# A change to a kernel

A Trainium2 kernel in Tile. Each change is traced through the code before it is run; then its result is given, and at the end why.

## The inputs

From the reference program:

~~~python
kernel_name = 'mk_perceiver_d1_seqx_r2_412ca3'
~~~

The reference program's inputs, by name, type and shape:

~~~text
x: float32 [16, 64, 512]
ctx_1024: float32 [16, 512, 512]
mask_BxS2_bf1: bool [16, 512]
L0_xattn_g_x: float32 [512]
L0_xattn_b_x: float32 [512]
L0_xattn_g_l: float32 [512]
L0_xattn_b_l: float32 [512]
L0_xattn_w_q: float32 [512, 512]
L0_xattn_w_kv: float32 [512, 1024]
L0_xattn_w_out: float32 [512, 512]
L0_xattn_g_o: float32 [512]
L0_xattn_b_o: float32 [512]
L0_attn_Wq: float32 [512, 512]
L0_attn_Wk: float32 [512, 512]
L0_attn_Wv: float32 [512, 512]
L0_attn_Wo: float32 [512, 512]
L0_attn_lambda_q1: float32 [32]
L0_attn_lambda_k1: float32 [32]
L0_attn_lambda_q2: float32 [32]
L0_attn_lambda_k2: float32 [32]
L0_attn_ln_w: float32 [64]
L0_attn_ln_b: float32 [64]
L0_ffn_w_gate: float32 [1408, 512]
L0_ffn_w_up: float32 [1408, 512]
L0_ffn_w_down: float32 [512, 1408]
~~~

## The kernel

This version passes the check below. Parts that the changes do not touch are left out, as marked.

~~~python
import math
from contextlib import ExitStack
import concourse.bass as bass
import concourse.tile as tile
from concourse import mybir
from concourse.masks import make_identity
from concourse._compat import with_exitstack
F32 = mybir.dt.float32
F32R = mybir.dt.float32r
U32 = mybir.dt.uint32
U8 = mybir.dt.uint8
AF = mybir.ActivationFunctionType
ALU = mybir.AluOpType
AX = mybir.AxisListType
PSUM = bass.MemoryType.PSUM
DRAM = bass.MemoryType.DRAM
P = 128
D = 512
KC = D // P
B = 16
S = 64
N = 512
NJ = N // P
NT = B * S // P
FF = 1408
BLK = 16
CHUNKS = [(at, min(D, FF - at)) for at in range(0, FF, D)]
MASKED = 3.0e38
BIG = 3.4e38
LN_EPS = 1e-5
RMS_EPS = 1e-8
HEAD_DIM = 32
LAMBDA_INIT = 0.8 - 0.6 * math.exp(-0.3 * 12)
MAGIC = 1.5 * 2.0**22
SHADE = 2.0**-21
def f32(t):
    return t.bitcast(F32)
class Common:
    def __init__(self, ctx, tc):
        nc = tc.nc
        self.tc, self.nc = tc, nc
        const = ctx.enter_context(tc.tile_pool(name="const", bufs=1))
        self.const = const
        self.ident = const.tile([P, P], F32, tag="ident", name="ident")
        make_identity(nc, self.ident)
        self.mhalf = const.tile([P, 8], F32, tag="mhalf", name="mhalf")
        nc.gpsimd.memset(self.mhalf, -0.5)
        self.mmagic = const.tile([P, 1], F32, tag="mmagic", name="mmagic")
        nc.gpsimd.memset(self.mmagic, -MAGIC)
        self.masked = const.tile([P, 1], F32, tag="masked", name="masked")
        nc.gpsimd.memset(self.masked, -MASKED)
        self.rsw, self.rsT = (const.tile([P, 32], F32, tag=n, name=n) for n in ("rsw", "rsT"))
        nc.gpsimd.memset(self.rsw, 0.0)
        self.x_mv = const.tile([P, NT, 3], F32, tag="x_mv", name="x_mv")
        self.x = [const.tile([P, D], F32, tag=f"x{t}", name=f"x{t}") for t in range(NT)]
        self.small = ctx.enter_context(tc.tile_pool(name="small", bufs=4))
        self.slots = ctx.enter_context(tc.tile_pool(name="slots", bufs=1))
        self.ps_mm = ctx.enter_context(tc.tile_pool(name="ps_mm", bufs=3, space=PSUM))
        self.ps_sim = ctx.enter_context(tc.tile_pool(name="ps_sim", bufs=2, space=PSUM))
        self.ps_av = ctx.enter_context(tc.tile_pool(name="ps_av", bufs=1, space=PSUM))
    def in_order(self):
        last = {}
        for ins in self.nc.cur_bb.bb.instructions:
            if ins.engine in last:
                self.tc.add_manual_dep(
                    ins,
                    last[ins.engine],
                    mybir.DependencyInfo(mybir.DependencyClass.NoSync, mybir.DependencyReason.DATA),
                    reason="in_order",
                )
            last[ins.engine] = ins.name
    def slot(self, n, name, dt=F32R, shape=(P, KC, D)):
        return self.slots.tile(list(shape), dt, tag=f"s{n}", name=name)
    def mm(self, name):
        return self.ps_mm.tile([P, D], F32, tag="mm", name=name)
    def tr(self, name):
        return self.ps_mm.tile([P, D], F32, tag="mm", name=name)
    def two(self, name):
        return self.ps_sim.tile([P, 2, D], F32, tag="sim", name=name)
    def product(self, *args, **kwargs):
        for _ in self.terms(*args, **kwargs):
            pass
    def terms(self, ps, parts, ks, start=True, stop=True):
        terms = [(0, 2), (0, 3), (1, 2)]
        n, last = 0, len(terms) * len(ks) - 1
        for i, j in terms:
            for k in ks:
                p = parts(k)
                self.nc.tensor.matmul(
                    ps, lhsT=p[i], rhs=p[j], start=start and n == 0, stop=stop and n == last
                )
                n += 1
            yield
    def split(self, hi, lo, src, by=None):
        self.nc.scalar.copy(hi, src)
        (by or self.nc.vector).tensor_tensor(lo, src, f32(hi), ALU.subtract)
    def rstd(self, var, n, eps, scale, name):
        nc = self.nc
        r = self.small.tile([P, n], F32, tag=f"rstd{n}", name=f"rstd_{name}")
        nc.gpsimd.tensor_scalar(r, var, scale, eps, ALU.mult, ALU.add)
        nc.gpsimd.tensor_tensor(r, r, self.mhalf[:, :n], ALU.pow)
        return r
    def moments(self, src, name, out=None):
        nc = self.nc
        st = self.small.tile([P, 6], F32, tag="st", name=f"st_{name}")
        mv = out if out is not None else self.small.tile([P, 2], F32, tag="mv", name=f"mv_{name}")
        nc.vector.bn_stats(st, src)
        nc.vector.bn_aggr(mv, st)
        r = mv[:, 1:2]
        nc.gpsimd.tensor_scalar(r, r, 1.0, LN_EPS, ALU.mult, ALU.add)
        nc.gpsimd.tensor_tensor(r, r, self.mhalf[:, :1], ALU.pow)
        return mv
    def normalize(self, dst, src, name, mv=None):
        mv = self.moments(src, name) if mv is None else mv
        self.nc.vector.tensor_scalar(dst, src, mv[:, 0:1], mv[:, 1:2], ALU.subtract, ALU.mult)
    def shift(self, src, name, mv):
        self.moments(src, name, mv[:, :2])
        self.nc.gpsimd.tensor_scalar(
            mv[:, 2:3], mv[:, 0:1], mv[:, 1:2], -1.0, ALU.mult, ALU.mult
        )
    def shifted(self, dst, src, mv):
        self.nc.scalar.activation(dst, src, AF.Identity, bias=mv[:, 2:3], scale=mv[:, 1:2])
    def transpose_chunks(self, pt, src, n):
        for c in range(n):
            self.nc.tensor.transpose(
                pt[:, c * P : (c + 1) * P], src[:, c * P : (c + 1) * P], self.ident
            )
    def fp4(self, *args, **kwargs):
        for _ in self.fp4_steps(*args, **kwargs):
            pass
    def fp4_steps(self, pool, w, n, name, first=None, second=None, tag="q_e"):
# ... lines 132 to 134 left out
        def blocks(t):
            return t.rearrange("p (n b) -> p n b", b=BLK)
        def spread(t):
            return t.unsqueeze(2).to_broadcast([P, nb, BLK])
        m = self.small.tile([P, nb], F32, tag="q_m", name=f"qm_{name}")
        s = self.small.tile([P, nb], F32, tag="q_s", name=f"qs_{name}")
        e = pool.tile([P, n], F32, tag=tag, name=f"qe_{name}")
        nc.vector.tensor_reduce(m, blocks(w), AX.X, ALU.max, apply_absolute_value=True)
        nc.vector.tensor_scalar(s, m, 1.0 / 6.0, 1e-12, ALU.mult, ALU.max)
        nc.vector.tensor_scalar(m, s, 1.0 + SHADE, None, ALU.mult)
        nc.vector.reciprocal(m, m)
        yield True
        first.tensor_tensor(blocks(w), blocks(w), spread(m), ALU.mult)
        yield True
        nc.vector.tensor_scalar(
            e.bitcast(U32), w.bitcast(U32), 0x7F800000, None, ALU.bitwise_and
        )
        nc.scalar.activation(e, e, AF.Relu, bias=self.mmagic, scale=MAGIC)
        yield True
        nc.vector.scalar_tensor_tensor(w, e, MAGIC, w, ALU.add, ALU.add)
        nc.vector.scalar_tensor_tensor(w, w, MAGIC, e, ALU.subtract, ALU.subtract)
        yield True
        second.tensor_tensor(blocks(w), blocks(w), spread(s), ALU.mult)
        yield True
GB = 4
GT = GB // 2
class Scratch:
    def __init__(self, ctx, tc):
        pool = ctx.enter_context(tc.tile_pool(name="scratch", bufs=1, space=DRAM))
        def dram(name, shape):
            return pool.tile(shape, F32, tag=name, name=name)
# ... lines 166 to 169 left out
        self.gu = {
            (w, c): dram(f"{w}_d{c}", [P, 2, KC, n])
            for w in ("g", "u")
            for c, (_, n) in enumerate(CHUNKS)
        }
        self.dn = [dram(f"d_d{c}", [P, 2, n // P, D]) for c, (_, n) in enumerate(CHUNKS)]
class Quantise:
    EVERY = 4
    def __init__(self, cm, sc, i):
        self.cm, self.sc = cm, sc
        self.jobs = []
        for c, (at, n) in enumerate(CHUNKS):
            for w, name in (("g", "w_gate"), ("u", "w_up")):
                self.jobs += [(w, c, k, i[name][k * P : (k + 1) * P, at : at + n]) for k in range(KC)]
        for c, (at, n) in enumerate(CHUNKS):
            self.jobs += [
                ("d", c, k, i["w_down"][at + k * P : at + (k + 1) * P, :]) for k in range(n // P)
            ]
        self.jobs.reverse()
        self.clock, self.active = 0, []
    def home(self, w1, w2):
        self.w1, self.w2 = w1, w2
    def tick(self, new=True):
        if new and self.jobs and self.clock % self.EVERY == 0:
            self.active.append(self.piece(*self.jobs.pop()))
        self.clock += 1
        self.active = [job for job in self.active if next(job, None)]
    def finish(self, all=False):
        while self.active or (all and self.jobs):
            self.tick(all)
    def piece(self, which, c, k, src):
        cm, nc = self.cm, self.cm.nc
        name, n = f"{which}_{c}_{k}", src.shape[1]
        w = self.w2.tile([P, D], F32, tag="tri", bufs=3, name=f"qw_{name}")[:, :n]
        nc.sync.dma_start(w, src)
        yield True
        yield True
        yield from cm.fp4_steps(self.w1, w, n, name, True, True)
        hl = self.w1.tile([P, 2, D], F32R, tag="q_hl", name=f"qhl_{name}")[:, :, :n]
        hi, lo = hl[:, 0, :], hl[:, 1, :]
        nc.vector.transpose(f32(lo), w)
        nc.scalar.copy(hi, f32(lo))
        yield True
        nc.vector.tensor_tensor(lo, f32(lo), f32(hi), ALU.subtract)
        yield True
        dst = self.sc.dn[c] if which == "d" else self.sc.gu[which, c]
        nc.sync.dma_start(dst[:, :, k, :], f32(hl))
class Context:
    def __init__(self, cm, sc, i):
        self.cm, self.sc, self.i = cm, sc, i
        self.nat, self.mv, self.rs, self.row, self.done = {}, {}, {}, {}, {}
        self.raw = None
    def load(self, b):
        if b < B:
            self.nat[b] = self.cm.slot(11, f"nat_{b}", F32)
            self.cm.nc.sync.dma_start(self.nat[b], self.i["ctx"][b].rearrange("(j p) d -> p j d", p=P))
            self.mv[b] = self.cm.small.tile([P, NJ, 2], F32, tag="cmv", name=f"cmv_{b}")
    def stats(self, b, j):
        if b < B:
            nc = self.cm.nc
            st = self.cm.small.tile([P, 6], F32, tag="st", name=f"cst_{b}_{j}")
            nc.vector.bn_stats(st, self.nat[b][:, j, :])
            nc.vector.bn_aggr(self.mv[b][:, j, :], st)
    def spread(self, b):
        if b >= B:
            return
        cm, nc, mv = self.cm, self.cm.nc, self.mv.pop(b)
        self.nat.pop(b)
        rs = self.rs[b] = cm.small.tile([P, NJ], F32, tag="rs", name=f"rs_{b}")
        nc.gpsimd.tensor_scalar(rs, mv[:, :, 1], 1.0, LN_EPS, ALU.mult, ALU.add)
        nc.gpsimd.tensor_tensor(rs, rs, cm.mhalf[:, :NJ], ALU.pow)
        nc.gpsimd.tensor_copy(cm.rsw[:, :NJ], rs)
    def flat(self, b):
        if b < B:
            cm, nc = self.cm, self.cm.nc
            nc.vector.transpose(cm.rsT, cm.rsw)
            rows = self.sc.rs[b].rearrange("o (j q n) -> q (o j) n", j=NJ, n=32)
            for q in range(P // 32):
                nc.sync.dma_start(rows[q], cm.rsT[q * 32 : q * 32 + NJ, :])
    def every(self, b):
        if b < B:
            self.row[b] = self.cm.slots.tile([P, N], F32, tag="row", bufs=2, name=f"row_{b}")
            self.cm.nc.sync.dma_start(self.row[b], self.sc.rs[b].to_broadcast([P, N]))
    def fetch(self, b, c):
        if b < B:
            if self.raw is None:
                self.raw = self.cm.slot(10, "raw", F32)
            self.cm.nc.sync.dma_start(self.raw[:, c, :], self.i["ctxT"][b][c * P : (c + 1) * P, :])
    def high(self, b, c):
        if b < B:
            if c == 0:
                self.done[b] = tuple(
                    self.cm.slot(6 + 2 * (b % 2) + h, f"x{h}_{b}") for h in range(2)
                )
            self.cm.nc.scalar.copy(self.done[b][0][:, c, :], self.raw[:, c, :])
    def low(self, b, c):
        if b < B:
            hi, lo = (t[:, c, :] for t in self.done[b])
            by = (self.cm.nc.vector, self.cm.nc.gpsimd)[c % 2]
            by.tensor_tensor(lo, self.raw[:, c, :], f32(hi), ALU.subtract)
class CrossWeights:
    NAMES = ("g_l", "b_l", "b_x", "g_x")
    def __init__(self, cm, i):
        self.cm, self.i = cm, i
        self.vec = cm.const.tile([P, len(self.NAMES) * KC], F32, tag="vec", name="vec")
        self.gl, self.bl, self.bx, self.gx = (
            self.vec[:, n * KC : (n + 1) * KC] for n in range(len(self.NAMES))
        )
        self.bq, self.bv = (cm.const.tile([P, KC], F32, tag=n, name=n) for n in ("bq", "bv"))
    def load(self, pool):
        self.rows = pool.tile([len(self.NAMES) * KC, P], F32, tag="vec", name="vec_rows")
        for n, name in enumerate(self.NAMES):
            self.cm.nc.sync.dma_start(
                self.rows[n * KC : (n + 1) * KC, :], self.i[name].rearrange("(c p) -> c p", p=P)
            )
    def turn(self):
        cm, nc = self.cm, self.cm.nc
        n = len(self.NAMES) * KC
        pt = cm.tr("vec_t")[:, :n]
        nc.tensor.transpose(pt, self.rows, cm.ident[:n, :n])
        nc.scalar.copy(self.vec, pt)
        nc.gpsimd.tensor_tensor(self.bl, self.bl, self.bx, ALU.subtract)
class SelfConstants:
    def __init__(self, cm, i):
        self.cm, self.i = cm, i
        nc, const = cm.nc, cm.const
        self.cos = const.tile([P, HEAD_DIM], F32, tag="cos", name="cos")
        self.sin = const.tile([P, HEAD_DIM], F32, tag="sin", name="sin")
        self.neglam = const.tile([P, 1], F32, tag="neglam", name="neglam")
        self.lnwb = const.tile([P, 2], F32, tag="lnwb", name="lnwb")
    def load(self):
        cm, nc, i = self.cm, self.cm.nc, self.i
        nc.sync.dma_start(self.cos, i["cos"])
        nc.sync.dma_start(self.sin, i["sin"])
        self.lv = cm.const.tile([P, 4, HEAD_DIM], F32, tag="lv", name="lv")
        for n, name in enumerate(("lq1", "lq2", "lk1", "lk2")):
            nc.sync.dma_start(self.lv[:, n, :], i[name].partition_broadcast(P))
    def work(self):
        cm, nc, lv = self.cm, self.cm.nc, self.lv
        nc.vector.tensor_tensor(lv[:, :2, :], lv[:, :2, :], lv[:, 2:, :], ALU.mult)
        dots = cm.const.tile([P, 2], F32, tag="dots", name="dots")
        nc.vector.tensor_reduce(dots, lv[:, :2, :], AX.X, ALU.add)
        nc.scalar.activation(dots, dots, AF.Exp)
        nc.vector.tensor_tensor(self.neglam, dots[:, 1:2], dots[:, 0:1], ALU.subtract)
        nc.vector.tensor_scalar(self.neglam, self.neglam, -LAMBDA_INIT, None, ALU.add)
    def load_norm(self, pool):
        self.rows = pool.tile([2, P], F32, tag="lnwb", name="lnwb_rows")
        for n, name in enumerate(("ln_w", "ln_b")):
            for h in range(2):
                self.cm.nc.sync.dma_start(
                    self.rows[n : n + 1, h * S : (h + 1) * S],
                    self.i[name].rearrange("(o p) -> o p", o=1),
                )
    def turn_norm(self):
        cm, nc = self.cm, self.cm.nc
        pt = cm.ps_av.tile([P, D], F32, tag="av", name="lnwb_t")[:, :2]
        nc.tensor.transpose(pt, self.rows, cm.ident[:2, :2])
        nc.vector.tensor_scalar(self.lnwb, pt, 1.0 - LAMBDA_INIT, None, ALU.mult)
def latents(tc, cm, sc, i, cw, cx, sa):
    with ExitStack() as ctx:
        _latents(ctx, tc, cm, sc, i, cw, cx, sa)
def _latents(ctx, tc, cm, sc, i, cw, cx, sa):
    nc = tc.nc
    pool = ctx.enter_context(tc.tile_pool(name="l_1", bufs=1, reuse_waits="tile"))
    groups = [range(g * GT, (g + 1) * GT) for g in range(NT // GT)]
    ones = pool.tile([P, P], F32, tag="ones", name="ones")
    nc.gpsimd.memset(ones, 1.0 / D)
    w_q = cm.slot(4, "wqh"), cm.slot(5, "wql")
    w_k = tuple(pool.tile([P, KC, D], F32R, tag=f"wk{h}", name=f"wk{h}") for h in "hl")
# ... lines 339 to 342 left out
    raws, lns, rows, zs, mvs, sums = {}, {}, {}, {}, {}, {}
    def load(*tiles):
        for p in tiles:
            nc.sync.dma_start(cm.x[p], i["x"][p * P : (p + 1) * P, :])
    def weight(name, *ks):
        for k in ks:
            raws[name, k] = pool.tile([P, D], F32, tag="raw", bufs=9, name=f"raw_{name}_{k}")
            nc.sync.dma_start(raws[name, k], source[name][k * P : (k + 1) * P, :])
    def high(name, w, k):
        nc.scalar.copy(w[0][:, k, :], raws[name, k])
    def low(name, w, k, by=None):
        by = by or (nc.vector, nc.gpsimd)[k % 2]
        by.tensor_tensor(w[1][:, k, :], raws[name, k], f32(w[0][:, k, :]), ALU.subtract)
    def split(name, w, *ks):
        for k in ks:
            high(name, w, k)
            low(name, w, k)
    def moments(p):
        st = cm.small.tile([P, 6], F32, tag="st", name=f"st_l_{p}")
        mv = mvs[p] = cm.small.tile([P, 2], F32, tag="mv", name=f"mv_l_{p}")
        nc.vector.bn_stats(st, cm.x[p])
        nc.vector.bn_aggr(mv, st)
        r = mv[:, 1:2]
        nc.gpsimd.tensor_scalar(r, r, 1.0 + LN_EPS, LN_EPS * LN_EPS, ALU.mult, ALU.add)
        nc.gpsimd.tensor_tensor(r, r, cm.mhalf[:, :1], ALU.pow)
    def norm(p):
        zs[p] = pool.tile([P, D], F32, tag="lz", bufs=2, name=f"lz_{p}")
        cm.normalize(zs[p], cm.x[p], f"l_{p}", mvs.pop(p))
    def turn(p):
        g, n = divmod(p, GT)
        if n == 0:
            lns[g] = tuple(
                pool.tile([P, KC, GT * P], F32R, tag=f"ln{h}", bufs=2, name=f"ln{h}_{g}") for h in "hl"
            )
        pt = cm.tr(f"lt_{p}")
        cm.transpose_chunks(pt, zs.pop(p), KC)
        ln = pool.tile([P, KC, P], F32, tag="ln", bufs=2, name=f"ln_{p}")
        for k in range(KC):
            src, scale, bias = pt[:, k * P : (k + 1) * P], cw.gl[:, k : k + 1], cw.bl[:, k : k + 1]
            if p == 1:
                nc.vector.tensor_scalar(ln[:, k, :], src, scale, bias, ALU.mult, ALU.add)
            else:
                nc.scalar.activation(ln[:, k, :], src, AF.Identity, bias=bias, scale=scale)
        rows[p] = ln
    def upper(*tiles):
        for p in tiles:
            g, n = divmod(p, GT)
            nc.vector.tensor_copy(lns[g][0][:, :, n * P : (n + 1) * P], rows[p])
    def lower(*tiles):
        for p in tiles:
            g, n = divmod(p, GT)
            hi, lo = (t[:, :, n * P : (n + 1) * P] for t in lns[g])
            nc.vector.tensor_tensor(lo, rows.pop(p), f32(hi), ALU.subtract)
    def bias(name, k):
        if k == 0:
            sums["b", name] = pool.tile([P, D], F32, tag="ws", name=f"ws_b{name}")
            nc.vector.tensor_scalar(sums["b", name], raws[name, 0], cw.bx[:, :1], None, ALU.mult)
        else:
            acc = sums["b", name]
            nc.vector.scalar_tensor_tensor(
                acc, raws[name, k], cw.bx[:, k : k + 1], acc, ALU.mult, ALU.add
            )
    def bias_sum(name, out, factor):
        ps = cm.ps_av.tile([P, D], F32, tag="av", name=f"b{name}")[:, :KC]
        acc = sums.pop(("b", name))
        for m in range(KC):
            nc.tensor.matmul(
                ps[:, m : m + 1],
                lhsT=acc[:, m * P : (m + 1) * P],
                rhs=ones[:, :1],
                start=True,
                stop=True,
            )
        nc.vector.tensor_scalar(out, ps, D * factor, None, ALU.mult)
    def scale(name, *ks):
        for k in ks:
            nc.scalar.mul(raws[name, k], raws[name, k], cw.gx[:, k : k + 1])
    def add(name, k):
        if k == 1:
            sums[name] = pool.tile([P, D], F32, tag="ws", name=f"ws_{name}")
            nc.gpsimd.tensor_tensor(sums[name], raws[name, 0], raws[name, 1], ALU.add)
        else:
            nc.gpsimd.tensor_tensor(sums[name], sums[name], raws[name, k], ALU.add)
    def mean(name):
        sums[name, "ps"] = cm.ps_av.tile([P, D], F32, tag="av", name=f"mean_{name}")
        nc.tensor.matmul(sums[name, "ps"], lhsT=ones, rhs=sums[name], start=True, stop=True)
    def centre(name, k):
        nc.vector.tensor_tensor(raws[name, k], raws[name, k], sums[name, "ps"], ALU.subtract)
    todo = {}
    def during(n, do, *args):
        todo.setdefault(n, []).append((do, args))
    done = 0
    def then():
        nonlocal done
        for do, args in todo.pop(done, ()):
            do(*args)
        done += 1
    def heads(g, what, w, dst, scale, bias=None):
        hi, lo = lns[g]
        st = pool.tile([P, KC, GT * P], F32, tag=f"{what}st", name=f"{what}st_{g}")
        def take(m, ps):
            if bias is None:
                nc.scalar.copy(st[:, m, :], ps)
            else:
                nc.scalar.activation(
                    st[:, m, :], ps, AF.Identity, bias=bias[:, m : m + 1], scale=scale
                )
# ... lines 450 to 452 left out
        for m in range(KC):
            cols = slice(m * P, (m + 1) * P)
            ps = cm.mm(f"l{what}_{g}_{m}")[:, : GT * P]
            terms = cm.terms(
                ps,
                lambda k, cols=cols: (w[0][:, k, cols], w[1][:, k, cols], hi[:, k, :], lo[:, k, :]),
                range(KC),
            )
# ... lines 461 to 472 left out
        for at, done, _ in ready:
            take(at, done)
        nc.sync.dma_start(dst[g], st)
    def values(g):
        hi, lo = lns[g]
        for n, p in enumerate(groups[g]):
            rows = slice(n * P, (n + 1) * P)
            ps = cm.mm(f"lv_{p}")
            cm.product(
                ps,
                lambda k: (hi[:, k, rows], lo[:, k, rows], w_v[0][:, k, :], w_v[1][:, k, :]),
                range(KC),
            )
            vst = pool.tile([P, D], F32, tag="vst", bufs=2, name=f"vst_{p}")
            then()
            nc.scalar.copy(vst, ps)
            nc.sync.dma_start(sc.v[p], vst)
    load(0, 1)
# ... lines 491 to 556 left out
    during(39, cx.spread, 1)
    for g, _ in enumerate(groups):
        heads(g, "k", w_k, sc.k, 1.0)
        heads(g, "q", w_q, sc.q, S**-0.5, cw.bq)
# ... lines 561 to 567 left out
def cross_attention(tc, cm, sc, i, cw, cx, w1, w2, att, quant):
# ... lines 569 to 573 left out
    for e in range(2):
        t = w2.tile([P, S + N + S + KC * S], F32, tag=f"fx{e}", name=f"mask{e}")
# ... lines 576 to 579 left out
    for name in ("g_o", "b_o"):
        rows_o[name] = w2.tile([P, D], F32, tag=name, name=name)
        nc.gpsimd.dma_start(rows_o[name], i[name].partition_broadcast(P))
    def columns_of(r):
        first = S * (1 - r)
        return slice(first, first + N + S), slice(S - first, S - first + N)
    state = {}
    half = (N + S) // 2
    def begin(b):
        if b >= B:
            return
        p, e = divmod(b, 2)
        g, n = divmod(b, GB)
        mine = slice(n * S, (n + 1) * S)
        mu = w1.tile([P, N], U8, tag="mu", name=f"mu_{b}")
        nc.sync.dma_start(mu, i["mask"][b : b + 1, :].to_broadcast([P, N]))
        with nc.allow_non_contiguous_dma(reason="the latents of a batch"):
            nc.sync.dma_start(queries[e], sc.q[g][:, :, mine])
        vl = w2.tile([P, D], F32, tag="two_l", bufs=2, name=f"vl_{b}")
# ... lines 599 to 605 left out
        state[b] = dict(mu=mu, vl=vl, k=[], v=[], tot=cm.small.tile([P, KC], F32, tag="tot", name=f"tot_{b}"))
    def mask(b):
        if b < B:
            nc.scalar.activation(
                masks[b % 2][:, S : S + N], state[b]["mu"], AF.Identity, bias=cm.masked, scale=MASKED
            )
    homes = [(w2, "four0"), (w1, "four1"), (w1, "four2"), (w1, "k0"), (w1, "k1"), (w1, "k2")]
    ends = {}
    def around(b, *ms):
        for m in ms if b < B else ():
            pool, tag = homes[(b * KC + m) % len(homes)]
            g, n = divmod(b, GB)
            mine = slice(n * S, (n + 1) * S)
            k = ends[b, m] = pool.tile([P, S + N + S], F32, tag=tag, name=f"k_{b}_{m}")
            with nc.allow_non_contiguous_dma(reason="the latents of a batch"):
                nc.sync.dma_start(k[:S, S + N :], sc.k[g][:S, m, mine])
                nc.sync.dma_start(k[S:, :S], sc.k[g][S:, m, mine])
    def keys(b, m):
        k = ends.pop((b, m))
        hi, lo = cx.done[b]
        cols = slice(m * P, (m + 1) * P)
        ps = cm.mm(f"pk_{b}_{m}")
        cm.product(
            ps, lambda c: (w_k[0][:, c, cols], w_k[1][:, c, cols], hi[:, c, :], lo[:, c, :]), range(KC)
        )
        nc.vector.tensor_tensor(k[:, S : S + N], ps, cx.row[b], ALU.mult)
        state[b]["k"].append(k)
    def values(b, t):
        hi, lo = cx.done[b]
        cols = slice(t * P, (t + 1) * P)
        ps = cm.mm(f"pv_{b}_{t}")
        cm.product(
            ps,
            lambda k: (hi[:, k, cols], lo[:, k, cols], w_v[0][:, k, :], w_v[1][:, k, :]),
            range(KC),
        )
        v = w1.tile([P, D], F32, tag="v", bufs=4, name=f"v_{b}_{t}")
        nc.scalar.mul(v, ps, cx.rs[b][:, t : t + 1])
        state[b]["v"].append(v)
    def scores(b, a):
        st = state[b]
        st["sim", a] = pss = [cm.two(f"sim_{b}_{a}_{r}") for r in range(2)]
        for h in range(2):
            for r in range(2):
                rows = slice(r * S, (r + 1) * S)
                at = columns_of(r)[0].start + h * half
                for c in range(2):
                    m = 2 * a + c
                    nc.tensor.matmul(
                        pss[r][c * S : (c + 1) * S, h, :half],
                        lhsT=queries[b % 2][rows, m, :],
                        rhs=st["k"][m][rows, at : at + half],
                        start=True,
                        stop=True,
                    )
    def softmax(b, a):
        st = state[b]
        st["pr", a] = w1.tile([P, 2, N + S], F32, tag="pr", bufs=2, name=f"pr_{b}_{a}")
        def two(t):
            return t.rearrange("p (h n) -> p h n", h=2)
        for r, ps in enumerate(st.pop(("sim", a))):
            mask = masks[b % 2][:, columns_of(r)[0]]
            pr = st["pr", a][:, r, :]
            least = cm.small.tile([P, 1], F32, tag="least", name=f"least_{b}_{a}_{r}")
# ... lines 670 to 676 left out
    def turn(b, a, r):
        st = state[b]
        pt = cm.tr(f"prt_{b}_{a}_{r}")
        cm.transpose_chunks(pt, st["pr", a][:, r, columns_of(r)[1]], NJ)
        turned(b, a, r, pt)
    def turned(b, a, r, pt):
        prT = w1.tile([P, NJ, P], F32, tag="prT", bufs=4, name=f"prT_{b}_{a}_{r}")
        nc.scalar.copy(prT, pt.rearrange("p (j q) -> p j q", q=P))
        state[b]["prT", a, r] = prT
    def turn_both(b):
        pt = cm.two(f"prt_{b}")
        for r in range(2):
            cm.transpose_chunks(pt[:, r, :], state[b]["pr", 1][:, r, columns_of(r)[1]], NJ)
        for r in range(2):
            turned(b, 1, r, pt[:, r, :])
    def turn_latents(b):
        st = state[b]
        prl = w2.tile([P, 2, P], F32, tag="two_h", bufs=2, name=f"prl_{b}")
        pt = cm.tr(f"prlt_{b}")[:, : 2 * P].rearrange("p (n q) -> p n q", q=P)
        for a in range(2):
            pr = st.pop(("pr", a)).rearrange("p r t -> p (r t)")
            nc.tensor.transpose(pt[:, a, :], pr[:, N : N + P], cm.ident)
        nc.scalar.copy(prl, pt)
        st["prl"] = prl
    def weigh(b, a, r):
        st = state[b]
        prT = st.pop(("prT", a, r))
        if (a, r) == (0, 0):
            st["av"] = cm.ps_av.tile([P, KC, S], F32, tag="av", name=f"av_{b}")
        lat = (st["prl"][:, a, :], st["vl"])
        pairs = [(prT[:, j, :], st["v"][j]) for j in range(NJ - 1)]
        pairs += [lat, (prT[:, NJ - 1, :], st["v"][NJ - 1])]
        for n, (w, v) in enumerate(pairs):
            for c in range(2):
                rows = slice(c * S, (c + 1) * S)
                at = (4 * a + 2 * c + r) * S
                nc.tensor.matmul(
                    st["av"][rows, 2 * a + r, :],
                    lhsT=w[:, rows],
                    rhs=v[:, at : at + S],
                    start=(n == 0),
                    stop=(n == len(pairs) - 1),
                )
    def collect(b):
        p, e = divmod(b, 2)
        st = state.pop(b)
        rt = cm.small.tile([P, KC], F32, tag="rt", name=f"rt_{b}")
        nc.vector.reciprocal(rt, st["tot"])
        if e == 0:
            state["o", p] = w1.tile([P, 2, 2, 2, S], F32, tag="o", bufs=2, name=f"o_{p}")
        o = state["o", p]
        for c in range(2):
            rows = slice(c * S, (c + 1) * S)
            nc.vector.tensor_tensor(
                o[e * S : (e + 1) * S, :, c, :, :],
                st["av"][rows].rearrange("p (a r) d -> p a r d", r=2),
                rt[rows].rearrange("p (a r) -> p a r", r=2).unsqueeze(3).to_broadcast([S, 2, 2, S]),
                ALU.mult,
            )
    def out_turn(p):
        o = state.pop(("o", p))
        pt = cm.tr(f"ot_{p}")
        cm.transpose_chunks(pt, o.rearrange("p a c r d -> p (a c r d)"), KC)
        oh = w1.tile([P, KC, P], F32R, tag="oh", name=f"oh_{p}")
        ol = w2.tile([P, KC, P], F32R, tag="ol", name=f"ol_{p}")
# ... lines 742 to 750 left out
    def out_product(p):
        oh, ol = state.pop(("oT", p))
        po = cm.mm(f"po_{p}")
        cm.product(
            po, lambda k: (oh[:, k, :], ol[:, k, :], w_o[0][:, k, :], w_o[1][:, k, :]), range(KC)
        )
        state["po", p] = po, cm.moments(po, f"o_{p}")
    def out_norm(p):
        po, mv = state.pop(("po", p))
        z = w2.tile([P, D], F32, tag="one", name=f"oz_{p}")
        cm.normalize(z, po, f"o_{p}", mv)
        state["oz", p] = z
    def out_add(p):
        z = state.pop(("oz", p))
        nc.gpsimd.tensor_tensor(z, z, rows_o["g_o"], ALU.mult)
        nc.gpsimd.tensor_tensor(z, z, rows_o["b_o"], ALU.add)
        nc.gpsimd.tensor_tensor(cm.x[p], cm.x[p], z, ALU.add)
    def out_moments(p):
        cm.shift(cm.x[p], f"a_{p}", cm.x_mv[:, p, :])
    raw_o = {}
    def load_o(k):
        raw_o[k] = w1.tile([P, D], F32, tag="o", bufs=2, name=f"raw_wo_{k}")
        nc.sync.dma_start(raw_o[k], i["w_out"][k * P : (k + 1) * P, :])
    def weight_o(k):
        raw = raw_o.pop(k)
        cm.split(w_o[0][:, k, :], w_o[1][:, k, :], raw, nc.gpsimd)
    def finish(b):
        for a in range(2):
            for r in range(2):
                weigh(b, a, r)
        collect(b)
# ... lines 782 to 786 left out
    for b in range(B):
        def tick():
            if b:
                quant.tick()
# ... lines 791 to 838 left out
        if last:
            att.split("Wq", 3)
            att.load("Wv")
        if b == 0:
            load_o(0)
# ... lines 844 to 882 left out
        cx.spread(b + 2)
        mask(b + 1)
        quant.tick()
        cx.load(b + 3)
    turn_both(B - 1)
    turn_latents(B - 1)
    att.product(0, "Wq")
    att.split("Wv", 0, 1)
    att.split("Wv", 2, 3)
    finish(B - 1)
    att.rope(0, "Wq")
    att.norm(1)
    att.product(0, "Wk")
    att.rope(0, "Wk")
    out_turn(NT - 1)
    att.product(0, "Wv")
    att.values(0)
    out_moments(NT - 2)
    att.end(0, sum=False)
    att.split("Wo", 0, 1)
    att.sum(0)
    att.product(1, "Wq")
    att.mix(0)
    att.product(1, "Wk")
    att.rope(1, "Wq")
    att.product(1, "Wv")
    att.values(1)
    att.rope(1, "Wk")
    att.norm(2)
    out_product(NT - 1)
    att.split("Wo", 2, 3)
    out_norm(NT - 1)
    att.end(1)
    assert not quant.active and not quant.jobs
    return {2: lambda: out_add(NT - 1), 3: lambda: out_moments(NT - 1)}
class SelfAttention:
    RAW = {"Wq": 10, "Wk": 11, "Wv": 10, "Wo": 11}
    HOME = {"Wq": 6, "Wk": 0, "Wv": 8, "Wo": 2}
    def __init__(self, cm, i, sa, w1, w2):
        self.cm, self.nc, self.i, self.sa, self.w1, self.w2 = cm, cm.nc, i, sa, w1, w2
        self.W, self.st = {}, {}
    def load(self, name):
        raw = self.st[name, "raw"] = self.cm.slot(self.RAW[name], f"{name}r", F32)
        self.nc.sync.dma_start(raw, self.i[name].rearrange("(k p) n -> p k n", p=P))
    def split(self, name, *ks):
        cm, raw = self.cm, self.st[name, "raw"]
        if ks[0] == 0:
            at = self.HOME[name]
            self.W[name] = cm.slot(at, f"{name}h"), cm.slot(at + 1, f"{name}l")
        hi, lo = self.W[name]
        for k in ks:
            cm.split(hi[:, k, :], lo[:, k, :], raw[:, k, :], (self.nc.vector, self.nc.gpsimd)[k % 2])
    def norm(self, t):
        cm = self.cm
        z = self.w2.tile([P, D], F32, tag="tri", bufs=3, name=f"z_{t}")
        cm.shifted(z, cm.x[t], cm.x_mv[:, t, :])
        self.st["z", t] = z
    def turn(self, t):
        cm, w2 = self.cm, self.w2
        pt = cm.tr(f"zt_{t}")
        cm.transpose_chunks(pt, self.st.pop(("z", t)), KC)
        zh = w2.tile([P, KC, P], F32R, tag="two_h", bufs=2, name=f"zh_{t}")
        zl = w2.tile([P, KC, P], F32R, tag="two_l", bufs=2, name=f"zl_{t}")
        cm.split(zh, zl, pt.rearrange("p (k n) -> p k n", n=P))
        self.st["zT", t] = zh, zl
    def product(self, t, name):
        zh, zl = self.st["zT", t]
        ps = self.cm.two(f"{name}_{t}")[:, 0, :] if name == "Wk" else self.cm.mm(f"{name}_{t}")
        wh, wl = self.W[name]
        self.cm.product(
            ps, lambda k: (zh[:, k, :], zl[:, k, :], wh[:, k, :], wl[:, k, :]), range(KC)
        )
        self.st["ps", t, name] = ps
    def values(self, t):
        v = self.st["v", t] = self.w1.tile([P, D], F32, tag="v", bufs=4, name=f"v_{t}")
        self.nc.scalar.copy(v, self.st.pop(("ps", t, "Wv")))
    def rope(self, t, name):
        nc, w1, sa = self.nc, self.w1, self.sa
        ps = self.st.pop(("ps", t, name))
        name = f"{name[1]}_{t}"
        G = D // HEAD_DIM
        cos = sa.cos.unsqueeze(1).to_broadcast([P, G, HEAD_DIM])
        sin = sa.sin.rearrange("p (n two) -> p n two", two=2)
        pairs = ps.rearrange("p (g n two) -> p g n two", g=G, two=2)
        c = w1.tile([P, D], F32, tag="prT", bufs=4, name=f"rc_{name}")
        s = w1.tile([P, D], F32, tag="o", bufs=2, name=f"rs_{name}")
        turned = s.rearrange("p (g n two) -> p g n two", g=G, two=2)
        def by_head(t):
            return t.rearrange("p (g n) -> p g n", g=G)
        nc.vector.tensor_tensor(by_head(c), by_head(ps), cos, ALU.mult)
        for n in range(2):
            nc.vector.tensor_tensor(
                turned[:, :, :, n],
                pairs[:, :, :, 1 - n],
                sin[:, :, n].unsqueeze(1).to_broadcast([P, G, HEAD_DIM // 2]),
                ALU.mult,
            )
        nc.gpsimd.tensor_tensor(c, c, s, ALU.add)
        self.st[name[0], t] = c
    def turn_qk(self, t):
        cm = self.cm
        for what, tag in (("q", "q_e"), ("k", "k0")):
            pt = cm.tr(f"{what}t_{t}")
            cm.transpose_chunks(pt, self.st.pop((what, t)), KC)
            turned = self.w1.tile([P, KC, P], F32, tag=tag, name=f"{what}T_{t}")
            self.nc.scalar.copy(turned, pt.rearrange("p (k n) -> p k n", n=P))
            self.st[what + "T", t] = turned
    def scores(self, t):
        qT, kT = self.st.pop(("qT", t)), self.st.pop(("kT", t))
        ps = self.st["sc", t] = [self.cm.two(f"sc_{t}_{n}") for n in range(2)]
        for c in range(KC):
            for e in range(2):
                cols = slice(e * S, (e + 1) * S)
                for s in range(4):
                    rows = slice(s * 32, (s + 1) * 32)
                    self.nc.tensor.matmul(
                        ps[s // 2][cols, s % 2, c * S : (c + 1) * S],
                        lhsT=qT[rows, c, cols],
                        rhs=kT[rows, c, cols],
                        start=True,
                        stop=True,
                    )
    def softmax(self, t):
        nc = self.nc
        mx = self.cm.small.tile([P, 16], F32, tag="mx", name=f"mx_{t}")
        ex = self.st["ex", t] = self.w1.tile([P, 16, S], F32, tag="q_hl", name=f"ex_{t}")
        for n, ps in enumerate(self.st.pop(("sc", t))):
            half = slice(8 * n, 8 * n + 8)
            sc = ps[:, :, : KC * S].rearrange("p s (c t) -> p s c t", t=S)
            m = mx[:, half].rearrange("p (s c) -> p s c", s=2)
            nc.vector.tensor_reduce(m, sc, AX.X, ALU.max)
            nc.vector.tensor_tensor(
                ex[:, half, :].rearrange("p (s c) t -> p s c t", s=2),
                sc,
                m.unsqueeze(3).to_broadcast([P, 2, KC, S]),
                ALU.subtract,
            )
    def exp(self, t):
        ex = self.st["ex", t]
        self.nc.scalar.activation(ex, ex, AF.Exp, scale=HEAD_DIM**-0.25)
    def sum(self, t):
        nc = self.nc
        sm = self.st["sm", t] = self.cm.small.tile([P, 16], F32, tag="sm", name=f"sm_{t}")
        nc.vector.tensor_reduce(sm, self.st["ex", t], AX.X, ALU.add)
        nc.vector.reciprocal(sm, sm)
        second = sm.rearrange("p (h two c) -> p h two c", h=2, two=2)[:, :, 1, :]
        nc.vector.tensor_scalar_mul(second, second, self.sa.neglam)
    def mix(self, t):
        nc = self.nc
        ex, sm = self.st.pop(("ex", t)), self.st.pop(("sm", t))
        nc.vector.tensor_tensor(ex, ex, sm.unsqueeze(2).to_broadcast([P, 16, S]), ALU.mult)
        w = self.st["w", t] = self.w1.tile([P, 8, S], F32, tag="k1", name=f"w_{t}")
        both = ex.rearrange("p (h two c) t -> p h two c t", h=2, two=2)
        nc.gpsimd.tensor_tensor(
            w.rearrange("p (c h) t -> p h c t", h=2), both[:, :, 0], both[:, :, 1], ALU.add
        )
    def turn_w(self, t):
        cm, nc = self.cm, self.nc
        w = self.st.pop(("w", t))
        pt = cm.tr(f"wt_{t}").rearrange("p (h n) -> p h n", n=S)
        for h in range(8):
            for e in range(2):
                rows = slice(e * S, (e + 1) * S)
                nc.tensor.matmul(
                    pt[rows, h, :],
                    lhsT=w[rows, h, :],
                    rhs=cm.ident[rows, rows],
                    start=True,
                    stop=True,
                )
        wT = self.st["wT", t] = self.w2.tile([P, 8, S], F32, tag="four0", name=f"wT_{t}")
        nc.scalar.copy(wT, pt)
    def weigh(self, t):
        v, wT = self.st.pop(("v", t)), self.st.pop(("wT", t))
        po = self.st["po", t] = self.cm.ps_av.tile([P, 8, S], F32, tag="av", name=f"o_{t}")
        for h in range(8):
            for e in range(2):
                rows = slice(e * S, (e + 1) * S)
                self.nc.tensor.matmul(
                    po[rows, h, :],
                    lhsT=wT[rows, h, :],
                    rhs=v[rows, h * S : (h + 1) * S],
                    start=True,
                    stop=True,
                )
    def squares(self, t):
        o = self.st["o", t] = self.w1.tile([P, 8, S], F32, tag="oh", name=f"on_{t}")
        self.nc.scalar.activation(o, self.st["po", t], AF.Square)
    def rms(self, t):
        cm = self.cm
        ms = cm.small.tile([P, 8], F32, tag="ms", name=f"ms_{t}")
        self.nc.vector.tensor_reduce(ms, self.st["o", t], AX.X, ALU.add)
        self.st["r", t] = cm.rstd(ms, 8, RMS_EPS, 1.0 / S, f"o_{t}")
    def scale(self, t):
        r = self.st.pop(("r", t)).unsqueeze(2).to_broadcast([P, 8, S])
        self.nc.vector.tensor_tensor(self.st["o", t], self.st.pop(("po", t)), r, ALU.mult)
    def turn_o(self, t):
        cm, nc, sa = self.cm, self.nc, self.sa
        o = self.st.pop(("o", t))
        pt = cm.tr(f"ot_{t}")
        cm.transpose_chunks(pt, o.rearrange("p h d -> p (h d)"), KC)
        oT = self.w2.tile([P, KC, P], F32, tag="ol", name=f"oT_{t}")
        nc.scalar.activation(
            oT,
            pt.rearrange("p (k n) -> p k n", n=P),
            AF.Identity,
            bias=sa.lnwb[:, 1:2],
            scale=sa.lnwb[:, 0:1],
        )
        oh = self.w1.tile([P, KC, P], F32R, tag="pr", bufs=2, name=f"oh_{t}")
        ol = self.w1.tile([P, KC, P], F32R, tag="pr", bufs=2, name=f"ol_{t}")
        cm.split(oh, ol, oT, nc.gpsimd)
        self.st["oT", t] = oh, ol
    def out(self, t):
        cm = self.cm
        oh, ol = self.st.pop(("oT", t))
        ps = cm.mm(f"wo_{t}")
        wh, wl = self.W["Wo"]
        cm.product(
            ps, lambda k: (oh[:, k, :], ol[:, k, :], wh[:, k, :], wl[:, k, :]), range(KC)
        )
        self.nc.vector.tensor_tensor(cm.x[t], ps, cm.x[t], ALU.add)
    def end(self, n, sum=True):
        if n < NT:
            self.turn_qk(n)
        if 0 <= n - 1:
            self.turn_w(n - 1)
        if n + 1 < NT:
            self.turn(n + 1)
        if n < NT:
            self.scores(n)
        if 0 <= n - 1:
            self.weigh(n - 1)
            self.squares(n - 1)
        if n < NT:
            self.softmax(n)
            self.exp(n)
        if 0 <= n - 1:
            self.rms(n - 1)
        if n < NT and sum:
            self.sum(n)
    def rest(self, ff, last):
# ... lines 1125 to 1127 left out
        def steps(n, part):
            for _ in range(parts[n][part] if n in parts else 0):
                next(norms)()
        for n in range(2, NT):
# ... lines 1132 to 1138 left out
            self.rope(n, "Wq")
            self.product(n, "Wv")
            if n == NT - 1:
                ff.weights(("u", 1), ("d", 0))
# ... lines 1143 to 1184 left out
class FeedForward:
    def __init__(self, tc, cm, sc, w1, w2, out):
        self.tc, self.cm, self.nc, self.sc, self.out = tc, cm, tc.nc, sc, out
        self.w1, self.w2 = w1, w2
        self.W, self.st = {}, {}
        self.steps = [(t, c) for t in range(2) for c in range(2)] + [(t, 2) for t in range(2)]
        self.steps += [(t, c) for t in range(2, NT) for c in range(len(CHUNKS))]
    def weights(self, *names):
        at = {
            ("g", 0): (4, 5),
            ("u", 0): (10, 11),
            ("d", 0): (6, 7),
            ("g", 1): (0, 1),
            ("u", 1): (8, 9),
# ... lines 1199 to 1203 left out
        bufs = {"prT": 4, "v": 4, "o": 2, "pr": 2}
        for w, c in names:
            src = self.sc.dn[c] if w == "d" else self.sc.gu[w, c]
            _, _, nk, n = src.shape
            for h, home in enumerate(at[w, c]):
# ... lines 1209 to 1211 left out
                else:
                    pieces = []
                    for x, tag in enumerate(home):
                        many = 2 if tag in ("four1", "four2", "q_hl", "pr") else 1
                        t = self.w1.tile(
# ... lines 1217 to 1223 left out
    def norm(self, t):
        for step in self.norm_steps(t):
            step()
    def norm_steps(self, t):
        cm, w2, st = self.cm, self.w2, self.st
        def begin():
            st["mv", t] = mv = cm.small.tile([P, 3], F32, tag="mv3", name=f"mv_f_{t}")
            cm.shift(cm.x[t], f"f_{t}", mv)
        def norm():
            z = st["z", t] = w2.tile([P, D], F32, tag=("g_o", "b_o")[t % 2], name=f"fz_{t}")
            cm.shifted(z, cm.x[t], st.pop(("mv", t)))
            st["fp4", t] = cm.fp4_steps(w2, z, D, f"x_{t}", True, True, tag="one")
        return [begin, norm] + 5 * [lambda: next(st["fp4", t])]
    def turn(self, t):
        cm, w2 = self.cm, self.w2
        pt = cm.tr(f"xt_{t}")
        cm.transpose_chunks(pt, self.st.pop(("z", t)), KC)
        both = w2.tile([P, 2, KC, P], F32R, tag=f"fx{t % 2}", name=f"fx_{t}")
        cm.split(both[:, 0], both[:, 1], pt.rearrange("p (k n) -> p k n", n=P))
        self.st["x", t] = both[:, 0], both[:, 1]
    def half(self, s, w, ps):
        t, c = s
        xh, xl = self.st["x", t]
        wh, wl = self.W[w, c, 0], self.W[w, c, 1]
        self.cm.product(ps, lambda k: (xh[:, k, :], xl[:, k, :], wh[k], wl[k]), range(KC))
    def gate(self, s):
        t, c = s
        both = self.cm.two(f"gu_{t}_{c}")
        self.st["gu", s] = [both[:, w, : CHUNKS[c][1]] for w in range(2)]
        self.half(s, "g", self.st["gu", s][0])
    def up(self, s):
        self.half(s, "u", self.st["gu", s][1])
    def hidden(self, s):
        self.gated(s)
        self.quantise(s)
    def gated(self, s):
        nc, w2 = self.nc, self.w2
        t, c = s
        width = CHUNKS[c][1]
        pg, pu = self.st.pop(("gu", s))
        h = w2.tile([P, D], F32, tag="tri", bufs=3, name=f"h_{t}_{c}")[:, :width]
        nc.scalar.activation(h, pg, AF.Silu)
        nc.vector.tensor_tensor(h, pu, h, ALU.mult)
        self.st["h", s] = h
    def quantise(self, s):
        t, c = s
        self.cm.fp4(self.w2, self.st["h", s], CHUNKS[c][1], f"h_{t}_{c}", tag="one")
    def turn_h(self, s):
        cm, w2 = self.cm, self.w2
        t, c = s
        n = CHUNKS[c][1]
        nk = n // P
        pt = cm.tr(f"ht_{t}_{c}")
        cm.transpose_chunks(pt, self.st.pop(("h", s)), nk)
        hh = w2.tile([P, KC, P], F32R, tag="two_h", bufs=2, name=f"hh_{t}_{c}")[:, :nk, :]
        hl = w2.tile([P, KC, P], F32R, tag="two_l", bufs=2, name=f"hl_{t}_{c}")[:, :nk, :]
        cm.split(hh, hl, pt[:, :n].rearrange("p (k n) -> p k n", n=P))
        self.st["hT", s] = hh, hl
    def down(self, s):
        cm, nc = self.cm, self.nc
# ... lines 1284 to 1286 left out
        if c == 0:
            if t % 2:
                self.st["dn", t] = cm.mm(f"dn_{t}")
            else:
                self.st["dn", t] = cm.ps_av.tile([P, D], F32, tag="av", name=f"dn_{t}")
        ps = self.st["dn", t]
# ... lines 1293 to 1301 left out
        if last:
            y = self.w2.tile([P, D], F32, tag="ol", name=f"y_{t}")
# ... lines 1304 to 1322 left out
    def rest(self):
        for n in range(3, len(self.steps) + 3):
            self.step(n)
@with_exitstack
def kernel_body(ctx: ExitStack, tc: tile.TileContext, i: dict, out: bass.AP):
    cm = Common(ctx, tc)
# ... lines 1329 to 1334 left out
    w2 = ctx.enter_context(tc.tile_pool(name="work_2", bufs=1, reuse_waits="tile"))
    w1 = ctx.enter_context(tc.tile_pool(name="work_1", bufs=1, reuse_waits="tile"))
# ... lines 1337 to 1341 left out
_INS = {
# ... lines 1343 to 1355 left out
    "Wk": "L0_attn_Wk",
    "Wv": "L0_attn_Wv",
    "Wo": "L0_attn_Wo",
    "lq1": "L0_attn_lambda_q1",
# ... lines 1360 to 1368 left out
def _rope_tables():
    import numpy as np
    d = HEAD_DIM
    inv = (1.0 / np.float32(10000.0) ** (np.arange(0, d, 2, dtype=np.float32) / np.float32(d))).astype(np.float32)
    freqs = np.arange(S, dtype=np.float32)[:, None] * inv[None, :]
    freqs = np.repeat(freqs, 2, axis=-1).astype(np.float32)
    cos, sin = np.cos(freqs), np.sin(freqs)
    sin[:, 0::2] *= -1.0
    return [np.ascontiguousarray(np.tile(a, (P // S, 1)).astype(np.float32)) for a in (cos, sin)]
def _squares(w):
    n, k = w.shape
    return w.reshape(n // 32, 32, k // 32, 32).transpose(2, 1, 0, 3).reshape(k, n)
def kernel(**inputs):
    import numpy as _np
# ... lines 1383 to 1388 left out
    given["ctxT"] = _np.ascontiguousarray(given["ctx"].transpose(0, 2, 1))
    for name in ("Wq", "Wk", "Wv", "Wo"):
        given[name] = _np.ascontiguousarray(given[name].T)
    for name in ("w_gate", "w_up", "w_down"):
# ... lines 1393 to 1398 left out
    for name, a in given.items():
        arrays[f"in_{name}_dram"] = a
        args[name] = nc.dram_tensor(
            f"in_{name}_dram", a.shape, _mybir.dt.from_np(a.dtype), kind="ExternalInput"
        ).ap()
    out = nc.dram_tensor("out_0_dram", (B * S, D), F32, kind="ExternalOutput").ap()
    with _tile.TileContext(nc, schedule_with_timeline_sim=True) as tc:
        kernel_body(tc, args, out)
    r = _run(nc, [arrays], core_ids=[0])
    return r.results[0]["out_0_dram"].reshape(B, S, D)
~~~

## The check

Each version is built for the chip and then run in the instruction-level simulator with its race detector on. The run must end, and the outputs must be finite and agree with the reference within bounds. A version can fail by a data race, a semaphore race, a deadlock, NaN or inf, wrong values, a read of memory that it has not written, or a refusal by the build. The simulator fills memory that was never written with NaN and refuses most reads of bytes that still belong to an earlier tile. Tile gives a tile its slot at its first write; tiles of one tag take their slots in the order in which the code first writes them, while other ready work may be reordered; a deadlock over slots is found when the kernel is built. The race detector takes semaphore waits and drains, with what follows from them, as order. Queue order serves between TensorE's matmuls and transposes, except in the row-tile case below; on another engine it does not order a compute instruction's write after an earlier compute instruction's read, whatever the distance. It also counts as data races, when nothing orders them, two engines on one PSUM bank and 32-partition quadrant, reads included; two matmuls from different row tiles of one tiling mode into one bank and quadrant; and two Pool instructions in which different Q7 cores both read or both write the same 16 partitions, the cores being counted from each operand's start partition. A wait on an engine's compute instruction covers its earlier compute instructions. Most reads of SBUF or PSUM bytes last written under another tensor's name are refused, padding included.

## Change 1, to the kernel above

~~~diff
--- before.py
+++ after.py
@@ -954,8 +954,11 @@
         )
         self.st["ps", t, name] = ps
     def values(self, t):
-        v = self.st["v", t] = self.w1.tile([P, D], F32, tag="v", bufs=4, name=f"v_{t}")
-        self.nc.scalar.copy(v, self.st.pop(("ps", t, "Wv")))
+        v = self.st["v", t] = self.w1.tile([P, 2, KC, S], F32, tag="v", bufs=4, name=f"v_{t}")
+        ps = self.st.pop(("ps", t, "Wv")).rearrange("p (c h d) -> p c h d", h=2, d=S)
+        for e in range(2):
+            for h in range(2):
+                self.nc.scalar.copy(v[h * S : (h + 1) * S, e], ps[e * S : (e + 1) * S, :, h, :])
     def rope(self, t, name):
         nc, w1, sa = self.nc, self.w1, self.sa
         ps = self.st.pop(("ps", t, name))
@@ -1039,32 +1042,25 @@
     def turn_w(self, t):
         cm, nc = self.cm, self.nc
         w = self.st.pop(("w", t))
-        pt = cm.tr(f"wt_{t}").rearrange("p (h n) -> p h n", n=S)
-        for h in range(8):
-            for e in range(2):
-                rows = slice(e * S, (e + 1) * S)
-                nc.tensor.matmul(
-                    pt[rows, h, :],
-                    lhsT=w[rows, h, :],
-                    rhs=cm.ident[rows, rows],
-                    start=True,
-                    stop=True,
-                )
-        wT = self.st["wT", t] = self.w2.tile([P, 8, S], F32, tag="four0", name=f"wT_{t}")
-        nc.scalar.copy(wT, pt)
+        pt = cm.tr(f"wt_{t}")
+        cm.transpose_chunks(pt, w.rearrange("p h t -> p (h t)"), KC)
+        wT = self.st["wT", t] = self.w2.tile([P, KC, P], F32, tag="four0", name=f"wT_{t}")
+        nc.scalar.copy(wT, pt.rearrange("p (c n) -> p c n", n=P))
     def weigh(self, t):
         v, wT = self.st.pop(("v", t)), self.st.pop(("wT", t))
         po = self.st["po", t] = self.cm.ps_av.tile([P, 8, S], F32, tag="av", name=f"o_{t}")
-        for h in range(8):
-            for e in range(2):
-                rows = slice(e * S, (e + 1) * S)
-                self.nc.tensor.matmul(
-                    po[rows, h, :],
-                    lhsT=wT[rows, h, :],
-                    rhs=v[rows, h * S : (h + 1) * S],
-                    start=True,
-                    stop=True,
-                )
+        for c in range(KC):
+            for h in range(2):
+                rows = slice(h * S, (h + 1) * S)
+                for e in range(2):
+                    cols = slice(e * S, (e + 1) * S)
+                    self.nc.tensor.matmul(
+                        po[cols, 2 * c + h, :],
+                        lhsT=wT[rows, c, cols],
+                        rhs=v[rows, e, c, :],
+                        start=True,
+                        stop=True,
+                    )
     def squares(self, t):
         o = self.st["o", t] = self.w1.tile([P, 8, S], F32, tag="oh", name=f"on_{t}")
         self.nc.scalar.activation(o, self.st["po", t], AF.Square)
~~~

### Trace

1. The diff, hunk by hunk.
- `values`: `v` (pool `w1`, tag `"v"`, bufs=4) goes from `[P, D]` to `[P, 2, KC, S]`; one ScalarE copy from the `"mm"` PSUM tile becomes four, each on 64 partitions.
- `turn_w`: 16 matmuls against `cm.ident[rows, rows]` become 4 full transposes into `pt` (tag `"mm"`); `wT` (tag `"four0"`) goes from `[P, 8, S]` to `[P, KC, P]`; one ScalarE copy.
- `weigh`: still 16 matmuls into `po` (`ps_av`, tag `"av"`, `[P, 8, S]`); the input partitions now follow `h`, the output partitions follow `e`.
No semaphore is written by hand in any hunk.

2. Space. `v`: 2·4·64·4 = 2048 bytes per partition, as before. `wT`: 4·128·4 = 2048 bytes, as before. `pt`: 512 fp32, one bank. `po`: 8·64·4 = 2048 bytes, one bank. No total moves.

3. The copies in `values`. `ps` is viewed as `"p (c h d) -> p c h d"`, so column `c*128 + h*64 + d`, head `2c+h`. The line is `copy(v[h*S:(h+1)*S, e], ps[e*S:(e+1)*S, :, h, :])`.
- e=0, h=0: PSUM 0–63 to SBUF 0–63.
- e=0, h=1: PSUM 0–63 to SBUF 64–127.
- e=1, h=0: PSUM 64–127 to SBUF 0–63.
- e=1, h=1: PSUM 64–127 to SBUF 64–127.
Shapes are `[64, 4, 64]` on both sides, fp32, PSUM read and SBUF write on ScalarE. Is all of `v` written? Two partition halves times two values of `e` cover the tile, under the name `v_{t}`, before `weigh` reads it. Content: `v[h*64+k, e, c, d]` is the value of key `k` of batch `e`, head `2c+h`.

4. Is the shift of 64 partitions legal on ScalarE? The Trainium skill (SBUF — State Buffer) states that an operand has its own start address and that the instruction carries one channel count; both sides have 64 channels. Whether the build restricts differing starts on ScalarE, the Trainium skill does not say. This stays open as a small risk of refusal. All four copies read `ps` on one engine, after the TensorE writes that Tile makes them wait on, so no second engine shares that bank; their writes are disjoint.

5. `turn_w`. `mix` writes `w.rearrange("p (c h) t -> p h c t", h=2)`, so the middle index of `w` is `2c+h`. Flattened, column `(2c+h)*64 + t = c*128 + h*64 + t`. Chunk `c` transposed gives `pt[h*64+t, c*128+p]` with `p = e*64+q`. For c=0 columns 0–127 are written, for c=3 columns 384–511, all 128 partitions each; the bank is fully written before `nc.scalar.copy(wT, ...)`. So `wT[h*64+t, c, e*64+q]` is the weight of query `q`, key `t`, batch `e`, head `2c+h`. These transposes use the whole array, so no row tiles are involved. The removed block took one row-tiled group away and no wait that a later instruction needs: Tile derives the waits on `w`, `pt` and `wT` from the new accesses.

6. Values in `weigh`. `lhsT=wT[rows, c, cols]` is keys × queries for batch `e`, head `2c+h`; `rhs=v[rows, e, c, :]` is keys × d for the same batch and head. Both start on partition `h*64`. The output `po[cols, 2*c+h, :]` has the old layout: partition `e*64+q`, head, d. All 2×8 blocks are written once with `start=True, stop=True`, so nothing accumulates and cleared written-bits do no harm. The arithmetic agrees with the old version.

7. Tile positions in `weigh`. K=64, M=64: the row tile is `h*64` (start of the inputs), the column tile is `e*64` (start of the output). For c=0:
- mm0: h=0, e=0, row tile 0, `po[0:64, 0, :]`, bytes 0–255, quadrants 0–1.
- mm1: h=0, e=1, row tile 0, `po[64:128, 0, :]`, quadrants 2–3.
- mm2: h=1, e=0, row tile 64, `po[0:64, 1, :]`, bytes 256–511, quadrants 0–1.
- mm3: h=1, e=1, row tile 64, `po[64:128, 1, :]`, quadrants 2–3.
A middle trip, c=2, writes bytes 1024–1535 in the same pattern; the last, c=3, bytes 1536–2047. Every one lies in the single bank of `po`.

8. Do two row tiles meet in one bank and quadrant? In the old loop `rows` served for `lhsT`, `rhs` and `po` alike: row tile 0 wrote only quadrants 0–1 and row tile 64 only quadrants 2–3. In the new loop mm0 (row tile 0) and mm2 (row tile 64) both write quadrants 0–1 of the bank, in the same 64×64 mode; mm1 and mm3 do so on quadrants 2–3, and mm2 against mm0 of the next `c` repeats it. The columns differ, but the Trainium skill (PSUM — Partial Sum Buffer) states that different row tiles may not access one bank at the same time, that software must synchronise them, and that such writes into one bank and quadrant raise the collision error.

9. Does anything order mm0 before mm2? Tile gives two TensorE instructions on one PSUM tile queue order only, and the check states that queue order does not serve across row tiles. A chain through another engine would close it. mm2 waits on the ScalarE copy into `wT`, on the `values` copies into `v[64:128]`, and on the release of the earlier `"av"` tile. All are produced before mm0 and none follows from mm0's completion. mm1, the only instruction between them, is a TensorE matmul with no reader waited on. `squares` reads `po` only after mm15. `in_order` adds `NoSync` edges, which are no semaphore waits. The pair is unordered on every schedule.

10. Contrast with the printed neighbours. `scores` sends each row tile `s` to `ps[s // 2][cols, s % 2, ...]`, a bank of its own. The cross-attention `weigh` slices `lhsT=w[:, rows]` on the free axis with all 128 input partitions. Neither has the pattern of step 8.

11. Remaining places. `end(1)` calls `turn_w(0)` and `weigh(0)` in the printed tail of `cross_attention`, so the pattern is reached at t=0. The tags `"v"`, `"four0"`, `"mm"`, `"av"` get the same tiles in the same order of first writes, so slot waits are unchanged. The bodies of `rest` and `weights` are partly left out and are not relied on.

12. Weighing. Values, coverage, space and slots close (steps 2, 3, 5, 6, 11). A build refusal would come first in time, but the only candidate is the partition-shifted ScalarE copy of step 4, which is merely possible. The row-tile conflict of steps 8 and 9 is certain whenever the program runs: mm0 and mm2 of `weigh(0)` write bank `"av"`, quadrants 0–1, from row tiles 0 and 64 with no wait between them. The forecast is a data race reported as a PSUM bank conflict in `weigh`.

Verdict before the run: it fails with a data race (chance of passing: 4 in 100).

### Result

The version failed with a data race.

~~~text
PsumBankConflict: PSUM bank conflict (core 0): PE WRITE(o_0_7100) and the earlier PE WRITE(o_0_7100) both use PSUM bank 7, partitions 0-31, and nothing orders them: the earlier instruction is PE instruction #3541 and engine PE is only synchronized with PE instructions through #3504. PSUM collision: two Tensor Engine matmuls from different row tiles (stationary operands at SBUF partitions 0 and 64, tiling mode 64x64) write the same PSUM bank quadrant (partitions 0-63 and 0-63) without ordering. The PE array runs different row tiles of one tiling mode concurrently; on trn2 this is NRT error 1004 (PSUM_COLLISION) at 4 or more fp32 columns per matmul and silently wrong sums at 1-2 columns.
Prior Instruction I-7101 :  PE Matmult wait:S[Activation_49]>=527 out=[dt.float32@o_0_7100_set:[[512, 64], [1, 64]]] in=[dt.float32@v_0_6865_set:[[512, 64], [1, 64]], dt.float32@wT_0_7055_set:[[512, 64], [1, 64]]] start_tensor_calc=True stop_tensor_calc=True tile_size=(64, 64) tile_position=(0, 0) 
Current Instruction I-7103 :  PE Matmult out=[dt.float32@o_0_7100_set+64:[[512, 64], [1, 64]]] in=[dt.float32@v_0_6865_set+32768:[[512, 64], [1, 64]], dt.float32@wT_0_7055_set+32768:[[512, 64], [1, 64]]] start_tensor_calc=True stop_tensor_calc=True tile_size=(64, 64) tile_position=(64, 0) 
~~~

## Trying a fix

Steps 8 and 9 found this. I-7101 is mm0 and I-7103 is mm2; bank 7 holds `o_0`. Only PE through #3504 is covered, while #3541 needs cover. `po[cols, 2 * c + h, :]` set it off. A repair can keep row tile and output quadrants paired; `scale` can restore token order, as `collect` does.

~~~diff
--- before.py
+++ after.py
@@ -1056,5 +1056,5 @@
                     cols = slice(e * S, (e + 1) * S)
                     self.nc.tensor.matmul(
-                        po[cols, 2 * c + h, :],
+                        po[rows, KC * e + c, :],
                         lhsT=wT[rows, c, cols],
                         rhs=v[rows, e, c, :],
@@ -1071,6 +1071,16 @@
         self.st["r", t] = cm.rstd(ms, 8, RMS_EPS, 1.0 / S, f"o_{t}")
     def scale(self, t):
-        r = self.st.pop(("r", t)).unsqueeze(2).to_broadcast([P, 8, S])
-        self.nc.vector.tensor_tensor(self.st["o", t], self.st.pop(("po", t)), r, ALU.mult)
+        r, po = self.st.pop(("r", t)), self.st.pop(("po", t))
+        o = self.st["o", t].rearrange("p (c h) d -> p c h d", h=2)
+        for e in range(2):
+            part = slice(KC * e, KC * (e + 1))
+            for h in range(2):
+                rows = slice(h * S, (h + 1) * S)
+                self.nc.vector.tensor_tensor(
+                    o[e * S : (e + 1) * S, :, h, :],
+                    po[rows, part, :],
+                    r[rows, part].unsqueeze(2).to_broadcast([S, KC, S]),
+                    ALU.mult,
+                )
     def turn_o(self, t):
         cm, nc, sa = self.cm, self.nc, self.sa
~~~

Row tile 0 now writes only partitions 0-63 of `po`, row tile 64 only 64-127. `squares` and `rms` work per partition and block, so they accept the order `(h, q)` by `(e, c)`. The four products in `scale` cover all of `o` and restore `(e, q)` by head `2c+h`. No tile grows. The shifted VectorE writes follow `collect`; the remaining risk is three more instructions per tile and whatever the left-out part of `rest` does between these calls. Chance of passing: 88 in 100.

The patched version passed the check.

The run confirms that the patched version passes in the simulator; it was not run on a chip. The patch cures the fault: `rows` again sets row tile and output quadrants, and no wait is added. Both hunks were tested only together. It gives up the token order of `po` and turns one product in `scale` into four. By the rule, a PSUM bank for each row tile, as the self-attention `scores` has, would also keep them apart. The three PSUM pools already take all eight banks (3 + 4 + 1). The forecast left the calls in `rest` open.

## Why change 1 failed

The rule comes from the Trainium skill (PSUM — Partial Sum Buffer): two TensorE writes from different row tiles of one tiling mode into one bank and quadrant collide, and software must keep them apart. Before the change `po[rows, h, :]` used the same `rows` as the inputs, so the two row tiles wrote disjoint quadrants. After it, `po[cols, 2 * c + h, :]` sent both row tiles to the same quadrants with only queue order between them.

A chip would be harmed too: the same page reports error 1004 at 4 or more fp32 columns per matmul, and these write 64 (not run on a chip).

The trace in hindsight. Step 8 decided it, with the table of step 7. Step 9 is false in one phrase, "mm2 waits on the ScalarE copy": I-7103 is printed with no wait, and the wait `S[Activation_49]>=527` stands on I-7101. The finding that the pair is unordered holds. The doubt of step 4 is settled for the build: it accepted the partition-shifted ScalarE copies, which the patched version keeps. That version also keeps `turn_w` and the matmul inputs, which supports steps 3 and 5, and the input side of step 6, in the simulator. Step 9 mentioned `in_order`, whose call is not printed; the verdict did not rest on it.

To carry over. When a change lets the input partitions of a small-K matmul follow a different loop index than its PSUM output partitions, list row tile, bank and quadrant for each matmul. Two row tiles of one tiling mode that write the same bank and quadrant need separate banks, separate quadrants, or a wait or an explicit drain between them, even where their columns are disjoint.
